# A change to a kernel

A Trainium2 kernel in Tile. Each change is traced through the code before it is run; then its result is given, and at the end why.

## The inputs

From the reference program:

~~~python
kernel_name = 'mk_sandwich_d1_jaxref_r4_7a4c79'
_drawn_inputs = setup_inputs
def setup_inputs(seed: int=0):
    np.random.seed(seed)
    _w = jnp.asarray
    def _L0_attn_setup():
        import jax, jax.numpy as jnp
        import numpy as np
        B, N, D = (8, 256, 256)
        H = 16
        HD = D // H
        key = jax.random.key(seed)
        ks = jax.random.split(key, 5)
        s = 0.02
        return {'x': jax.random.normal(ks[0], (B, N, D), dtype=jnp.float32), 'w_attn': jax.random.normal(ks[1], (D, 3 * D), dtype=jnp.float32) * s, 'b_attn': jnp.zeros((3 * D,), dtype=jnp.float32), 'w_proj': jax.random.normal(ks[2], (D, D), dtype=jnp.float32) * s, 'b_proj': jnp.zeros((D,), dtype=jnp.float32)}
    _L0_attn_in = _L0_attn_setup()
    def _L0_ffn_setup():
        import jax, jax.numpy as jnp
        import numpy as np
        D_IN, D_HID = (256, 1024)
        def _ternary(key, shape):
            return jax.random.randint(key, shape, -1, 2).astype(jnp.float32)
        def _tlin(x, w, s):
            return jnp.einsum('bsi,oi->bso', x, w) * s
        key = jax.random.key(seed)
        ks = jax.random.split(key, 12)
        inv = lambda fan: 1.0 / np.sqrt(fan).astype(np.float32)
        return {'x': jax.random.normal(ks[0], (4, 512, D_IN), dtype=jnp.float32), 'w1_w': _ternary(ks[1], (D_HID, D_IN)), 'w1_s': jax.random.uniform(ks[2], (D_HID,), dtype=jnp.float32) * inv(D_IN), 'w2_w': _ternary(ks[3], (D_HID, D_IN)), 'w2_s': jax.random.uniform(ks[4], (D_HID,), dtype=jnp.float32) * inv(D_IN), 'h1_w': _ternary(ks[5], (D_HID, D_HID)), 'h1_s': jax.random.uniform(ks[6], (D_HID,), dtype=jnp.float32) * inv(D_HID), 'h2_w': _ternary(ks[7], (D_HID, D_HID)), 'h2_s': jax.random.uniform(ks[8], (D_HID,), dtype=jnp.float32) * inv(D_HID), 'w3_w': _ternary(ks[9], (D_IN, D_HID)), 'w3_s': jax.random.uniform(ks[10], (D_IN,), dtype=jnp.float32) * inv(D_HID)}
    _L0_ffn_in = _L0_ffn_setup()
    _d = {'L0_attn_x': _L0_attn_in['x'], 'L0_attn_w_attn': _L0_attn_in['w_attn'], 'L0_attn_b_attn': _L0_attn_in['b_attn'], 'L0_attn_w_proj': _L0_attn_in['w_proj'], 'L0_attn_b_proj': _L0_attn_in['b_proj'], 'L0_ffn_w1_w': _L0_ffn_in['w1_w'], 'L0_ffn_w1_s': _L0_ffn_in['w1_s'], 'L0_ffn_w2_w': _L0_ffn_in['w2_w'], 'L0_ffn_w2_s': _L0_ffn_in['w2_s'], 'L0_ffn_h1_w': _L0_ffn_in['h1_w'], 'L0_ffn_h1_s': _L0_ffn_in['h1_s'], 'L0_ffn_h2_w': _L0_ffn_in['h2_w'], 'L0_ffn_h2_s': _L0_ffn_in['h2_s'], 'L0_ffn_w3_w': _L0_ffn_in['w3_w'], 'L0_ffn_w3_s': _L0_ffn_in['w3_s']}
    _x0 = _d['L0_attn_x']
    _d['L0_attn_x'] = jax.random.normal(jax.random.fold_in(jax.random.key(seed), 1), (1, 4096, 256), dtype=_x0.dtype)
    del _x0
    return _d
def setup_inputs(seed=0):
    import zlib
    import numpy as np
    out = dict(_drawn_inputs(seed))
    spreads = {'L0_attn_b_attn': (0.0, 0.1), 'L0_attn_b_proj': (0.0, 0.1)}
    factors = {}
    for name, (base, spread) in spreads.items():
        noise = np.random.default_rng([zlib.crc32(name.encode()), seed]).standard_normal(out[name].shape)
        drawn = base * np.exp(spread * noise) if base else spread * noise
        out[name] = jnp.asarray(drawn.astype(out[name].dtype))
    for name, factor in factors.items():
        out[name] = (out[name] * factor).astype(out[name].dtype)
    return out
~~~

## The kernel

This version passes the check below. Parts that the changes do not touch are left out, as marked.

~~~python
from collections import deque
from contextlib import ExitStack
from itertools import chain, cycle, product
import concourse.bass as bass
import concourse.tile as tile
from concourse import mybir
from concourse._compat import with_exitstack
from concourse.masks import make_identity
F32 = mybir.dt.float32
F32R = mybir.dt.float32r
AF = mybir.ActivationFunctionType
ALU = mybir.AluOpType
AX = mybir.AxisListType
PSUM = bass.MemoryType.PSUM
P = 128
QB = 512
NT = QB // P
NEG = -1.0e30
EPS = 1e-5
# ... lines 20 to 25 stand in the diff
    BESIDE, PE, ACT, HEAD, HALF = "beside", "pe", "act", "head", "half"
    def __init__(self, beside=lambda: None):
        self.work = deque()
# ... lines 29 to 35 stand in the diff
            self.beside()
            done = next(gen, False)
        return done
    def add(self, name, gen, size, products=0):
        self.work.append([name, gen, size, True, products])
    def run(self, job):
        job[2] = max(job[2] - 1, 0)
        job[4] -= job[3] == self.PE
        job[3] = self.piece(job[1])
        if job[3] is False:
            self.work.remove(job)
        return job[3] is not False
    def step(self):
        while self.work:
            job = self.open or self.work[0]
            more = self.run(job)
            self.open = job if job[3] == self.HALF else None
            if more:
                return
    def pace(self, left):
        for _ in range(-(-sum(size for _, _, size, *_ in self.work) // left)):
            self.step()
    def beat(self, slack, places):
        crowded = sum(job[4] for job in self.work) > places
        acts = min(slack + 1, 3) if slack else int(crowded)
        clear = True
        for job in list(self.work):
            if job[3] == self.ACT:
                while acts and job[3] == self.ACT:
                    acts -= 1
                    self.run(job)
            elif job[3] == self.PE:
                if clear and (slack or crowded):
                    self.run(job)
                    slack = crowded = 0
# ... lines 71 to 92 stand in the diff
            self.step()
@with_exitstack
def sandwich_kernel(
    ctx: ExitStack,
    tc: tile.TileContext,
    x: bass.AP,
    w_attn: bass.AP,
    b_attn: bass.AP,
    w_proj: bass.AP,
    b_proj: bass.AP,
    w1: bass.AP,
    w1_s: bass.AP,
    w2: bass.AP,
    w2_s: bass.AP,
    h1: bass.AP,
    h1_s: bass.AP,
    h2: bass.AP,
    h2_s: bass.AP,
    w3: bass.AP,
    w3_s: bass.AP,
    out: bass.AP,
):
    nc = tc.nc
    S, D = x.shape
    F = w1.shape[1]
    H = 16
    HD = D // H
    HW = 32
    VW = HD + 1
    G = H // 4
    NB = S // QB
    DC = D // P
    FC = F // P
    SCALE = HD ** -0.5
    const = ctx.enter_context(tc.tile_pool(name="const", bufs=1))
    lent = []
    xpool = ctx.enter_context(tc.tile_pool(name="xpool", bufs=3))
    scratch = ctx.enter_context(
        tc.tile_pool(name="scratch", bufs=1, space=bass.MemoryType.DRAM)
    )
    stat = ctx.enter_context(tc.tile_pool(name="stat", bufs=3))
    def rows(src, j):
        return src[j * QB : (j + 1) * QB, :].rearrange("(t p) d -> p t d", p=P)
    def load_block(j, src=x):
        t = xpool.tile([P, NT, D], F32, tag="x", name=f"x{j}")
        nc.sync.dma_start(out=t, in_=rows(src, j))
        return t
    x1 = [
        scratch.tile([QB, D], F32, tag=f"x1_{j}", name=f"x1_{j}") for j in range(NB)
    ]
    xb = {j: load_block(j) for j in range(2)}
    flag = ctx.enter_context(tc.tile_pool(name="flag", bufs=1)).tile(
# ... lines 145 to 151 stand in the diff
        key: scratch.tile(list(src.shape), F32, tag=f"r_{key}", name=f"r_{key}")
        for key, src in sources.items()
    }
    ident = const.tile([P, P], F32, tag="ident", name="ident")
    make_identity(nc, ident)
    nc.vector.tensor_reduce(
        other, ident.rearrange("p (h e) -> p e h", e=HW)[:, HD, :], AX.X, ALU.add
    )
    nc.vector.tensor_scalar(other, other, -1.0, 1.0, ALU.mult, ALU.add)
    neghalf = const.tile([P, NT], F32, tag="neghalf", name="neghalf")
    nc.gpsimd.memset(neghalf, -0.5)
    def layernorm_stats(src, mv, t):
        st = stat.tile([P, nc.vector.BN_STATS_DIM], F32, tag="bn", name="bn")
        nc.vector.bn_stats(st, src)
        nc.vector.bn_aggr(mv[:, t, :], st)
    def mean_of(src, mv, t):
        lent.append(True)
        junk = const.tile([P, D], F32, tag="junk", name="junk")
        nc.scalar.activation(
            junk, src, AF.Identity, scale=-1.0 / D, accum_out=mv[:, t, 0:1]
        )
    def spread_of(src, mv, t):
# ... lines 174 to 178 left out
    def rstd_of(mv):
        ve = stat.tile([P, NT], F32, tag="ve", name="ve")
        nc.gpsimd.tensor_scalar(ve, mv[:, :, 1], 1.0 / D, EPS, ALU.mult, ALU.add)
        rstd = stat.tile([P, NT], F32, tag="rstd", name="rstd")
        nc.gpsimd.tensor_tensor(rstd, ve, neghalf, ALU.pow)
        return rstd
    def shift_and_scale(dst, src, mv, rstd, t, engine):
        engine.tensor_scalar(
            dst, src, mv[:, t, 0:1], rstd[:, t : t + 1], ALU.add, ALU.mult
        )
    def layernorm_rstd(mv):
        n = mv.shape[1]
        ve = stat.tile([P, n], F32, tag=f"ve{n}", name="ve")
        nc.vector.tensor_scalar_add(ve, mv[:, :, 1], EPS)
        rstd = stat.tile([P, n], F32, tag=f"rstd{n}", name="rstd")
# ... lines 194 to 208 left out
    for key, at in (("h1", 0), ("h2", FC)):
# ... lines 210 to 217 left out
    weighed = [scratch.tile([G, P, QB], F32, tag=f"av_{j}", name=f"avd_{j}") for j in range(NB)]
    inverse = [scratch.tile([H, QB], F32, tag=f"inv_{j}", name=f"invd_{j}") for j in range(NB)]
    PREP, PROJECT, NORM = 26, 28, 12
    def project(j, room):
        last = j == NB - 1
        xj = room.block(j)
        nc.sync.dma_start(out=xj, in_=rows(x, j))
        sums = stat.tile([P, H * QB // P], F32, tag="sums", name=f"sums_{j}")
        heads = weighed[j].rearrange("g (h e) n -> (g h) e n", e=HW)
        nc.sync.dma_start(out=sums, in_=heads[:, HD, :].rearrange("h (a n) -> h a n", a=8))
        for _ in range(5 if 1 < j < NB - 1 else 3):
            yield True
        if not last:
            nc.vector.tensor_reduce(least[:, j : j + 1], sums, AX.X, ALU.min)
        nc.vector.tensor_scalar(sums, sums, 1.0e-30, None, ALU.max)
        nc.vector.reciprocal(sums, sums)
        yield Background.HEAD
        nc.sync.dma_start(out=inverse[j].rearrange("h (a n) -> (h a) n", a=8), in_=sums)
        oT, inv = room.features(j)
        for c in range(DC):
            mine = slice(8 * c, 8 * (c + 1))
            nc.sync.dma_start(out=oT[:, c, :], in_=heads[mine, 0:HD, :])
            nc.sync.dma_start(
                out=inv[:, c, :],
                in_=inverse[j][mine, None, :].to_broadcast([8, HD, QB]),
            )
        for _ in range(4):
# ... lines 245 to 249 left out
        yield Background.PE
        y = room.tokens(j)
        mv = stat.tile([P, NT, 2], F32, tag="mv", name=f"mvy_{j}")
        for half in range(0, NT, 2):
            ps = room.bank(f"py_{j}_{half}").rearrange("p (t f) -> p t f", t=2)
            for t in range(2):
                for c in range(DC):
                    mark = room.within(DC * t + c, c > 0)
# ... lines 258 to 266 left out
            if last:
                nc.vector.tensor_tensor(
# ... lines 269 to 271 left out
                    ALU.add,
# ... lines 273 to 275 left out
            else:
                lent.append(True)
                nc.scalar.copy(y[:, half : half + 2, :], ps)
                nc.gpsimd.tensor_tensor(
# ... lines 280 to 282 left out
                    ALU.add,
                )
            yield Background.PE if half < NT - 2 else Background.ACT
        if not last:
            for t in range(NT):
                mean_of(y[:, t, :], mv, t)
                yield Background.ACT
                spread_of(y[:, t, :], mv, t)
                yield Background.ACT if t < NT - 1 else True
        rstd = (layernorm_rstd if last else rstd_of)(mv)
        for t in range(NT):
            (normalize if last else shift_and_scale)(
                y[:, t, :], y[:, t, :], mv, rstd, t, nc.gpsimd
            )
            nc.gpsimd.tensor_tensor(y[:, t, :], y[:, t, :], xj[:, t, :], ALU.add)
# ... lines 298 to 300 left out
    def norm_block(j, room, done, early=None):
# ... lines 302 to 308 left out
        mv = stat.tile([P, NT, 2], F32, tag="mv", name=f"mvf_{j}")
# ... lines 310 to 313 left out
        xh = room.tokens(j)
# ... lines 315 to 319 left out
        pts = room.banks(f"ptf_{j}")
# ... lines 321 to 327 left out
    ALL_ENGINES = {
        mybir.EngineType.PE,
# ... lines 330 to 342 left out
    def attention(shared):
        xT0, W = [], {}
        if not shared:
            xb.clear()
            xb.update({j: load_block(j) for j in range(2)})
        with ExitStack() as actx:
# ... lines 349 to 351 left out
            wk1 = actx.enter_context(tc.tile_pool(name="wk1", bufs=1))
            qp = actx.enter_context(tc.tile_pool(name="qp", bufs=2 if shared else 3))
            if shared:
                top = actx.enter_context(tc.tile_pool(name="top", bufs=2))
            ep = actx.enter_context(tc.tile_pool(name="ep", bufs=7 if shared else 5))
            ps_s = actx.enter_context(
                tc.tile_pool(name="ps_s", bufs=3 if shared else 2, space=PSUM)
            )
            ps_av = actx.enter_context(tc.tile_pool(name="ps_av", bufs=1, space=PSUM))
            ps_m = actx.enter_context(
                tc.tile_pool(name="ps_m", bufs=1 if shared else 3, space=PSUM)
            )
            def bank(name):
                return ps_m.tile([P, 512], F32, tag="m", name=name)
            def two_banks(name):
                return ps_s.tile([P, 2, QB], F32, tag="s", name=name)
            class Room:
                def within(self, n, fine=False):
                    if shared:
                        return Background.HALF if n else Background.BESIDE
                    return None if fine else Background.BESIDE
                def bank(self, name):
                    return bank(name) if shared else two_banks(name)[:, 0, :]
                def banks(self, name):
                    if shared:
                        both = two_banks(name)
                        return [both[:, c, :] for c in range(DC)]
                    return [self.bank(f"{name}_{c}") for c in range(DC)]
                def block(self, j):
                    return xpool.tile([P, NT, D], F32, tag="x", name=f"x{j}")
                def features(self, j):
                    places = ((wk1, "o"), (const, "xT0l") if shared else (wk1, "T"))
# ... lines 384 to 397 left out
            def constants():
                two = aw.tile([P, 2], F32, tag="two", name="two")
                nc.vector.tensor_reduce(
                    two,
                    ident.rearrange("p (i pr e) -> p pr i e", i=2, pr=2)[:, :, :, 0:2],
                    AX.XY,
                    ALU.add,
# ... lines 405 to 412 left out
                nc.gpsimd.affine_select(
# ... lines 414 to 418 left out
                    pattern=[[-1, P]],
# ... lines 420 to 422 left out
            ones, identr, mask = (None,) * 3 if shared else constants()
# ... lines 424 to 426 left out
            lag = LAG + shared
            halves_of = {
                (s, j): scratch.tile([H, 2, 2, HD, QB], F32, tag=f"{s}_{j}", name=f"{s}_{j}")
                for s in "kq"
                for j in range(NB)
            }
            def features(j, s, c, engine):
                i = "qk".index(s)
                ps = room.bank(f"p{s}_{j}_{c}")
                cuts = 2 if shared else 1
                for n, (cut, d) in enumerate(product(range(cuts), range(DC))):
                    yield room.within(n)
# ... lines 439 to 459 left out
                for half, part in enumerate((hi, lo)):
                    for d in range(2):
                        at = (d, half) if i else (half, d)
                        queue = nc.gpsimd if shared and j < 2 and half else nc.sync
                        queue.dma_start(
                            out=halves_of[s, j][8 * c : 8 * (c + 1), at[0], at[1]], in_=part
                        )
                stored.add((s, j, c))
# ... lines 468 to 480 left out
            chunks = [(n, c) for n in range(G * NB) for c in range(n // G + 1)]
            RING = 2 * NB
            kT, asked = {}, [0]
            def keys(n, c):
                for pr in range(2):
                    kT[n, c, pr] = load_rows(
                        f"k{asked[0] % RING}_{pr}", f"k{n}_{c}_{pr}", "k", c, 4 * (n % G) + 2 * pr
                    )
                asked[0] += 1
            def ask(n, kt):
                while asked[0] < len(chunks) and chunks[asked[0]][0] <= n + (1 if shared else 2):
                    if asked[0] >= RING and chunks[asked[0] - RING] >= (n, (kt - 1) // NT):
                        return
                    if n >= 2 * G and kt % 2:
                        return
                    keys(*chunks[asked[0]])
                    if n >= 2 * G:
                        return
            xTs, stored = {}, set()
            def prep(j, engine=nc.gpsimd):
# ... lines 501 to 503 left out
                yield Background.ACT
                mv = stat.tile([P, NT, 2], F32, tag="mv", name=f"mv_{j}")
                ahead = j < 2
                for t in range(NT):
                    if ahead:
                        layernorm_stats(xj[:, t, :], mv, t)
                    else:
                        mean_of(xj[:, t, :], mv, t)
                        yield Background.ACT
                        spread_of(xj[:, t, :], mv, t)
                    yield Background.ACT if t < NT - 1 else True
                v_j = kv.tile([P, NT, H * VW + HD], F32, tag=f"v{j}", name=f"v{j}")
                vb.append(v_j)
                nc.gpsimd.memset(v_j[:, :, H * VW :], 0.0)
                v_heads = v_j[:, :, 0 : H * VW].rearrange("p t (h e) -> p t h e", e=VW)
                nc.gpsimd.memset(v_heads[:, :, :, HD:VW], 1.0)
# ... lines 520 to 527 left out
                yield Background.PE
                xT = xTs[j] = wk1.tile([P, DC, QB], F32, tag="T", name=f"xT_{j}")
                for c in range(DC):
                    ps = room.bank(f"pt_{j}_{c}")
                    for t in range(NT):
                        if shared and t == NT // 2:
                            yield Background.HALF
# ... lines 535 to 539 left out
                    if shared or c == DC - 1:
                        yield Background.PE
                halver = nc.vector if shared and ahead else engine
                for c in range(DC):
                    for s in "kq":
                        yield from features(j, s, c, halver)
                        yield Background.PE
                for half in range(0, NT, 2):
                    ps = room.bank(f"pv_{j}_{half}").rearrange("p (t f) -> p t f", t=2)
                    for t in range(2):
                        for c in range(DC):
                            mark = room.within(DC * t + c, c > 0)
# ... lines 552 to 561 left out
                    nc.scalar.copy(
                        v_heads[:, half : half + 2, :, 0:HD],
                        ps.rearrange("p t (h d) -> p t h d", d=HD),
                    )
                    yield Background.PE if half < NT - 2 else True
            def maxima(j, g):
                mcol = mcols[g % 2]
                neg = stat.tile([P, NT, 4], F32, tag="neg", name=f"neg_{j}_{g}")
                for t in range(NT):
                    mx = stat.tile([P, 4, NB], F32, tag="mx", name=f"mx_{j}_{g}_{t}")
# ... lines 572 to 574 left out
            class MaxUnit:
                def __init__(self, j, g, t, c, pr, n, mx, neg, mcol):
                    self.at = j, g, t, c, pr
                    self.n, self.mx, self.neg, self.mcol = n, mx, neg, mcol
                    self.ps = {h: bank(f"pm_{j}_{g}_{t}_{c}_{h}") for h in (2 * pr, 2 * pr + 1)}
                    self.diagonal = c == j
                def products(self):
                    j, g, t, c, pr = self.at
                    n = self.n
                    for i, ps in enumerate(self.ps.values()):
                        r = slice(i * P // 2, (i + 1) * P // 2)
                        nc.tensor.matmul(
                            ps[:, 0:n],
                            lhsT=qT[j, g][pr][r, t * P : (t + 1) * P],
                            rhs=kT[G * j + g, c, pr][r, 0:n],
# ... lines 590 to 592 left out
                def finish(self, hold=False):
                    j, g, t, c, pr = self.at
                    n = self.n
                    heads = list(self.ps.items())
                    if hold:
                        h, ps = heads.pop(0)
# ... lines 599 to 602 left out
                        heads.append((h, held))
                    for h, ps in heads:
# ... lines 605 to 615 left out
                        if not self.diagonal:
                            nc.vector.tensor_reduce(
                                self.mx[:, h, c : c + 1], ps[:, 0:n], AX.X, ALU.max
                            )
                            continue
                        nc.vector.tensor_tensor_reduce(
# ... lines 622 to 626 left out
                            op0=ALU.add,
# ... lines 628 to 633 left out
                    nc.vector.tensor_reduce(
                        neg[:, t, :], self.mx[:, :, 0 : j + 1], AX.X, ALU.max, negate=True
# ... lines 636 to 638 left out
                    high = stat.tile([P, NT, 4], F32R, tag="high", name=f"high_{j}_{g}")
                    nc.vector.tensor_copy(high, neg)
                    col = mcol.rearrange("p t (i pr e) -> p t pr i e", i=2, pr=2)
                    by_pair = [a.rearrange("p t (pr i) -> p t pr i", pr=2) for a in (neg, high)]
                    nc.vector.tensor_copy(col[:, :, :, :, 0], by_pair[1])
                    nc.vector.tensor_tensor(col[:, :, :, :, 1], *by_pair, ALU.subtract)
                    return True
                def to_rows(self):
                    j, g = self.at[:2]
                    ps = two_banks(f"pmt_{j}_{g}")[:, 0, :]
# ... lines 649 to 660 left out
            class ScoreUnit:
                def __init__(self, j, g, kt, pr, alone=False):
                    self.at = j, g, kt, pr
                    c, tt = divmod(kt, NT)
                    self.k = kT[G * j + g, c, pr][:, tt * P : (tt + 1) * P]
# ... lines 666 to 668 left out
                    if alone:
                        self.ps = [bank(f"{name}_{i}") for i in range(2)]
# ... lines 671 to 674 left out
                def products(self):
# ... lines 676 to 686 left out
                def finish(self):
                    j, g, kt, pr = self.at
                    q0 = self.q0
                    e = ep.tile([P, 2, QB], F32, tag="e", name=f"e_{j}_{g}_{kt}_{pr}")
                    at = 0
                    for ps in self.sources:
                        n = ps.shape[1]
                        nc.scalar.activation(
                            e[:, at : at + n, q0:],
                            ps[:, :, q0:],
                            AF.Exp,
                        )
                        at += n
                    if self.diagonal:
                        at = e[:, :, q0 : q0 + P]
                        nc.gpsimd.affine_select(
                            out=at,
                            in_=at,
                            compare_op=ALU.is_ge,
                            fill=0.0,
                            base=0,
                            pattern=[[0, 2], [1, P]],
                            channel_multiplier=-1,
                        )
                    return e
            class SharedUnit:
                def __init__(self, j, g, at, places):
                    self.at, self.places = (j, g), places
                    self.both = two_banks(f"s_{j}_{g}_{at}")
                    self.e = None
                def products(self):
                    j, g = self.at
                    for kt, pr, col, n in self.places:
                        c, tt = divmod(kt, NT)
                        for i in range(2):
                            r = slice(i * P // 2, (i + 1) * P // 2)
                            nc.tensor.matmul(
                                self.both[:, i, col : col + n],
                                lhsT=kT[G * j + g, c, pr][r, tt * P : (tt + 1) * P],
# ... lines 726 to 729 left out
                def maximum(self):
                    nc.vector.tensor_reduce(
                        next(columns), self.both.rearrange("p a n -> p (a n)"), AX.X, ALU.max
                    )
                def finish(self):
                    j, g = self.at
                    e = self.e = ep.tile([P, 2, QB], F32, tag="e", name=f"e_{self.both.name}")
                    nc.scalar.activation(e, self.both, AF.Exp, bias=shifts[j])
                    diagonal = [place for place in self.places if place[0] >= NT * j]
                    blocks = e.rearrange("p a (b n) -> p (a b) n", n=P)
                    for kt, pr, col, n in diagonal:
                        if pr and len(diagonal) == 2 and n == 2 * P:
                            continue
                        here = blocks[:, col // P :: 2 if n == 2 * P else NT, :]
                        nc.gpsimd.affine_select(
                            out=here,
                            in_=here,
                            compare_op=ALU.is_ge,
                            fill=0.0,
                            base=0,
                            pattern=[[0, here.shape[1]], [1, P]],
                            channel_multiplier=-1,
                        )
# ... lines 753 to 755 left out
                    yield (
                        [[(kt, pr, 0, QB)] for pr in range(2)],
                        [(kt, QB, lambda es, h: es[h // 2][:, h % 2, :])],
                    )
                yield (
                    [[(whole + 1, pr, 0, 3 * P), (whole + 3, pr, 3 * P, P)] for pr in range(2)],
                    [
                        (whole + 1, 3 * P, lambda es, h: es[h // 2][:, h % 2, 0 : 3 * P]),
                        (whole + 3, P, lambda es, h: es[h // 2][:, h % 2, 3 * P :]),
                    ],
                )
                yield (
                    [[(whole + 2, pr, 2 * pr * P, 2 * P) for pr in range(2)]],
                    [
                        (
                            whole + 2,
                            2 * P,
                            lambda es, h: es[0][:, h % 2, h // 2 * 2 * P : (h // 2 + 1) * 2 * P],
                        )
                    ],
                )
            def width(j):
                return 2 * NT * j + 5
# ... lines 779 to 785 stand in the diff
                    if not self.queue or self.queue[0][0] > now:
# ... lines 787 to 795 stand in the diff
                        settled = shared and (j, g) == items[-1] and kt == NT * j - 1
                        for h in range(4):
                            o = (4 * g + h) * VW
                            nc.tensor.matmul(
                                self.av[h * HW : (h + 1) * HW, QB - n :],
                                lhsT=vb[kt // NT][:, kt % NT, o : o + HW],
                                rhs=of(es, h),
                                start=(kt == 0 or kt == self.again),
                                stop=(kt == final or settled),
                            )
                    if settled:
                        self.part = wk1.tile([P, QB], F32, tag="av_sb", name=f"part_{j}_{g}")
# ... lines 808 to 816 stand in the diff
                        if self.part is None:
                            av_sb = wk1.tile([P, QB], F32, tag="av_sb", name=f"av_sb_{j}_{g}")
                            lent.append(True)
                            nc.scalar.copy(av_sb, self.av)
                        else:
                            av_sb = self.part
# ... lines 823 to 836 stand in the diff
                    for n, tag in ((2, "run"), (NB, "within"), (1, "close"), (1, "some"))
                )
                nc.gpsimd.memset(run, -3.0e38)
            PW = 256
            fit = aw.tile([P, PW], F32, tag="fit", name="fit")
            nc.gpsimd.memset(fit, 1.0)
            def halve_weights():
                places = [
                    (key, (slice(c * P, (c + 1) * P), slice(o, o + PW)))
                    for key, src in sources.items()
                    for c in range(src.shape[0] // P)
                    for o in range(0, src.shape[1], PW)
                ]
                loaded, done = deque(), deque()
                def load(key, at):
                    w = wk2.tile([P, PW], F32, tag="wc", name="wc")
                    nc.sync.dma_start(out=w, in_=sources[key][at])
                    loaded.append(w)
                def store():
                    key, at, hi = done.popleft()
                    nc.sync.dma_start(out=rounded[key][at], in_=hi.bitcast(F32))
                load(*places[0])
                yield True
                for n, (key, at) in enumerate(places):
                    if done:
                        store()
                    if n + 1 < len(places):
                        load(*places[n + 1])
                    w = loaded.popleft()
                    hi = wk2.tile([P, PW], F32R, tag="wh", name="wh")
                    nc.gpsimd.tensor_copy(hi, w)
                    nc.gpsimd.tensor_tensor(w, w, hi, ALU.subtract)
                    nc.gpsimd.tensor_scalar(w, w, 0.0, None, ALU.is_equal)
                    nc.gpsimd.tensor_tensor(fit, fit, w, ALU.mult)
                    done.append((key, at, hi))
                    yield True
                store()
            def rise_of(at, cols, name):
                rise = stat.tile([P, cols.shape[1]], F32, tag="rise", name=name)
                nc.vector.tensor_scalar(
                    rise, cols, shifts[at], RISE, ALU.add, ALU.is_le
                )
                nc.vector.tensor_reduce(within[:, at : at + 1], rise, AX.X, ALU.min)
# ... lines 880 to 891 stand in the diff
                good = stat.tile([P, 2], F32, tag="good", name="good")
                nc.vector.tensor_reduce(good[:, 0:1], fit, AX.X, ALU.min)
                nc.vector.tensor_reduce(good[:, 1:2], within, AX.X, ALU.min)
                nc.vector.tensor_tensor(good[:, 1:2], good[:, 1:2], close, ALU.mult)
                ps = two_banks("pgood")[0:1, 0, 0:2]
                nc.tensor.matmul(ps, lhsT=neghalf[:, 0:1], rhs=good, start=True, stop=True)
                nc.vector.tensor_scalar(flag, ps, -0.5 * P, None, ALU.is_gt)
            bg = Background((lambda: None) if shared else (lambda: unit_beside()))
            halving = halve_weights()
            actx.enter_context(tc.manual_schedule(engines=ALL_ENGINES))
            room = Room()
            def norm_first():
                xj = xb[0] = load_block(0, x1[0])
                for _ in range(3):
                    yield True
                yield Background.ACT
                mv = stat.tile([P, NT, 2], F32, tag="mv", name="mvf_0")
                for t in range(NT):
                    mean_of(xj[:, t, :], mv, t)
                    yield Background.ACT
                    spread_of(xj[:, t, :], mv, t)
                    yield Background.ACT if t < NT - 1 else True
                rstd = rstd_of(mv)
                xh = room.tokens(0)
# ... lines 916 to 919 left out
                yield Background.PE
# ... lines 921 to 924 left out
                for c in range(DC):
                    ps = room.bank(f"ptf_0_{c}")
                    for t in range(NT):
                        if t == NT // 2:
                            yield Background.HALF
# ... lines 930 to 936 left out
                    yield Background.PE if c < DC - 1 else True
# ... lines 938 to 945 left out
            items = [(j, g) for j in range(NB) for g in range(G)]
# ... lines 947 to 950 left out
            def issue(unit, **how):
                unit.products()
                done = unit.finish(**how)
# ... lines 954 to 960 left out
            def unit_beside():
                j, g = item
                if not begun_pair and 1 <= j < NB - 1 and g < G - 1 and len(ahead) < NT:
# ... lines 964 to 970 left out
            def biases():
                ps = two_banks("pb")[:, 0, 0:D]
# ... lines 973 to 980 left out
                nc.vector.tensor_tensor(bp, bp, ps, ALU.add)
            works = [prep(0, nc.vector), prep(1, nc.gpsimd)]
            for work in works:
                while bg.piece(work) != Background.PE:
                    pass
            nc.vector.tensor_scalar(bqk[:, 0:DC], bqk[:, 0:DC], SCALE, None, ALU.mult)
            while ("q", 0, 0) not in stored:
                bg.piece(works[0])
            for n in range(2):
                queries(*items[n])
                keys(*chunks[n])
            while bg.piece(works[0]) is not False:
                pass
            biases()
            if shared:
                bg.add(("prep", 1), works[1], PREP)
                bg.work[0][3] = Background.PE
                while ("k", 1, 0) not in stored:
                    bg.step()
            else:
                while bg.piece(works[1]) is not False:
                    pass
# ... lines 1003 to 1008 stand in the diff
                        bg.step()
# ... lines 1010 to 1015 stand in the diff
                    for key in ("w1", "w2"):
                        W[key] = weight_pieces(key, TAGS[key])
                        load_pieces(rounded[key], W[key])
# ... lines 1019 to 1027 stand in the diff
                    ask(n, p)
                    if (g, p) == (1, 2) and j + 2 < NB:
                        bg.add(("prep", j + 2), prep(j + 2), PREP)
                    if (g, p) == (0, 2) and j:
                        rise_of(j - 1, mxs[j - 1], f"rise_{j}")
                    units = [SharedUnit(j, g, f"{p}_{i}", at) for i, at in enumerate(shapes)]
                    for unit in units:
                        unit.products()
                        values.step(now)
                        now += 1
                        unit.maximum()
                        if n or p:
# ... lines 1040 to 1055 stand in the diff
                    values.step(now)
                    now += 1
                count_unfit()
            if not shared:
                while issued < first[1] + LEAD:
                    for args in next(stream):
                        issue(MaxUnit(*args))
                    issued += 1
                rows_of(now + 4)
                for n, (j, g) in enumerate(items):
                    if n + 2 < len(items):
                        queries(*items[n + 2])
                    if g == G - 1 and j < EARLY:
                        bg.finish(("prep", j + 2))
                    if g == 1 and j > EARLY:
                        bg.finish(("prep", j + 1))
                    if (j, g) == (NB - 1, G - 2):
                        bg.add(("norm", 0), norm_block(0, room, first_features), NORM)
                    item = j, g
                    if g == G - 1:
                        issued += len(ahead)
                        ahead.clear()
                    begun = issued
                    goal = min(first[min(n + 2, len(items))] + LEAD, first[-1])
                    for kt in range(count[n]):
                        ask(n, kt)
                        if (g, kt) == (0, 2) and j + 2 < NB:
                            bg.add(("prep", j + 2), prep(j + 2), PREP, 7)
                        due = begun + (goal - begun) * (kt + 1) // count[n] - issued
                        pairs = [next(stream) for _ in range(due)]
                        issued += due
# ... lines 1087 to 1103 left out
                        part = (kt, QB - q0, lambda es, h, q0=q0: es[h // 2][:, h % 2, q0:])
                        values.add(j, g, [part], es, now - 1)
                        rows_of(now)
                        if j < EARLY:
                            bg.pace(count[n] - kt + count[n] * max(G - 2 - g, 0))
                        else:
                            past = max(kt - NT * j, 0)
                            bg.beat(past, (NT - 1) * (G + 1 - g) - past)
# ... lines 1112 to 1115 left out
            bg.finish()
        return xT0, W
    def feed_forward(halves, xT0, W):
        parts = 2 if halves else 1
        with ExitStack() as fctx:
# ... lines 1121 to 1129 left out
            class Room:
                def within(self, n, fine=False):
                    return None if fine else Background.BESIDE
                def bank(self, name):
                    return ps_t.tile([P, QB], F32, tag="t", name=f"{name}_{parts}")
                def banks(self, name):
                    return [self.bank(f"{name}_{c}") for c in range(DC)]
# ... lines 1137 to 1148 left out
            room, bg = Room(), Background()
# ... lines 1150 to 1193 left out
            def linear(key, ocs, src, kc, name, late=0):
                banks = [ps_f.tile([P, QB], F32, tag="f", name=f"{name}_{oc}") for oc in ocs]
                ws = [weights(key, oc, kc) for oc in ocs]
                for cs in filter(len, (range(kc - late), range(kc - late, kc))):
                    for ps, w in zip(banks, ws):
                        for c in cs:
                            for i, part in enumerate(src):
                                nc.tensor.matmul(
                                    ps,
                                    lhsT=w[c],
                                    rhs=single(part[:, c, :]),
# ... lines 1205 to 1210 left out
            if not halves:
                xTs[0] = activations(DC, "xTf0")
                nc.vector.tensor_tensor(xTs[0][0], *xT0, ALU.add)
            due = []
            def leave(j, y, mv, ts, rstd):
                for i, t in enumerate(range(ts.start, ts.stop)):
# ... lines 1217 to 1220 left out
                    (nc.vector if (j, t) == (NB - 1, NT - 1) else nc.gpsimd).tensor_tensor(
                        y[:, t, :], y[:, t, :], xb[j][:, t, :], ALU.add
# ... lines 1223 to 1229 left out
            for j in range(NB):
                xT = xTs[j]
                ha = activations(FC, f"ha{parts}_{j}")
                if j + 1 < NB:
                    early = load_block(0, x1[j + 1])
                if j == 1:
                    bg.add("project", project(NB - 1, room), PROJECT)
                for oc in range(FC):
# ... lines 1238 to 1246 left out
                    bg.step()
                if j + 1 < NB:
                    norm = norm_block(j + 1, room, keep_features(j + 1), early)
                    bg.add("norm", norm, NORM)
                src = ha
                for layer, (key, sc) in enumerate((("h1", sh1), ("h2", sh2))):
# ... lines 1253 to 1260 left out
                    ):
# ... lines 1262 to 1264 left out
                        for _ in range(1 + (j == 1)):
                            bg.step()
                    src = hb
                bg.finish()
                y = f1.tile([P, NT, D], F32, tag="yf", name=f"yf{parts}_{j}")
                mv = stat.tile([P, NT, 2], F32, tag="mv", name=f"mvo{parts}_{j}")
                def outputs(ts, late=0):
                    banks = {t: ps_f.tile([P, QB], F32, tag="f", name=f"pyf{parts}_{j}_{t}") for t in ts}
                    for cs in filter(len, (range(FC - late), range(FC - late, FC))):
                        for t, ps in banks.items():
                            for c in cs:
                                for i, part in enumerate(src):
                                    nc.tensor.matmul(
                                        ps[:, 0:D],
                                        lhsT=single(part[:, c, t * P : (t + 1) * P]),
# ... lines 1280 to 1285 left out
                for t, ps in chain(outputs(range(2), 2), *(outputs([t]) for t in range(2, NT))):
                    nc.vector.tensor_tensor(y[:, t, :], ps[:, 0:D], s3, ALU.mult)
                    layernorm_stats(y[:, t, :], mv, t)
                    if j == NB - 1:
                        one = slice(t, t + 1)
                        due.append((j, y, mv, one, layernorm_rstd(mv[:, one, :])))
                        while len(due) > (t < NT - 1):
                            leave(*due.pop(0))
                if j < NB - 1:
# ... lines 1295 to 1331 left out
~~~

## The check

Each version is built for the chip and then run in the instruction-level simulator with its race detector on. The run must end, and the outputs must be finite and agree with the reference within bounds. A version can fail by a data race, a semaphore race, a deadlock, NaN or inf, wrong values, a read of memory that it has not written, or a refusal by the build. The simulator fills memory that was never written with NaN and refuses most reads of bytes that still belong to an earlier tile. Tile gives a tile its slot at its first write; tiles of one tag take their slots in the order in which the code first writes them, while other ready work may be reordered; a deadlock over slots is found when the kernel is built. The race detector takes semaphore waits and drains, with what follows from them, as order. Queue order serves between TensorE's matmuls and transposes, except in the row-tile case below; on another engine it does not order a compute instruction's write after an earlier compute instruction's read, whatever the distance. It also counts as data races, when nothing orders them, two engines on one PSUM bank and 32-partition quadrant, reads included; two matmuls from different row tiles of one tiling mode into one bank and quadrant; and two Pool instructions in which different Q7 cores both read or both write the same 16 partitions, the cores being counted from each operand's start partition. A wait on an engine's compute instruction covers its earlier compute instructions. Most reads of SBUF or PSUM bytes last written under another tensor's name are refused, padding included.

## Change 1, to the kernel above

~~~diff
--- before.py
+++ after.py
@@ -20,6 +20,7 @@
 LEAST = 2.0**-12
 RISE = 24.0
 LAG = 2
+PACE = ["2", "2", "2.", "2.", "11.11.."] + ["1.1.1.1."] + ["1.1.1.1.."] * 2
 EARLY = 2
 LEAD = 3
 class Background:
@@ -29,7 +30,7 @@
         self.beside = beside
         self.at = 0
         self.open = None
-        self.rested = 0
+        self.place = self.last = 0
     def piece(self, gen):
         done = next(gen, False)
         while done == self.BESIDE:
@@ -71,22 +72,27 @@
             elif clear or job[3] != self.HEAD:
                 self.run(job)
             clear = clear and not job[4]
-    def even(self, products, every, acts, rest):
+    def even(self, pattern, acts):
         self.at += 1
-        pe = 0 if self.at % every or self.at < self.rested else products
-        act = self.at % acts == 1 % acts
+        due = pattern[self.place]
+        pe, rest = (0, True) if due == "." else (int(due), False)
+        ready = any(job[3] in (self.PE, self.HALF) for job in self.work)
+        act = (rest or not ready or "." not in pattern) and self.at - self.last >= acts
+        if rest or ready:
+            self.place = (self.place + 1) % len(pattern)
         for job in list(self.work):
             if job[3] in (self.PE, self.HALF):
                 while pe and job[3] in (self.PE, self.HALF) and self.open in (None, job):
                     pe -= 1
                     self.run(job)
                     self.open = job if job[3] == self.HALF else None
-                    if rest and not self.open:
-                        pe, act, self.rested = 0, False, self.at + rest
+                    if not self.open:
+                        pe, self.place = 0, len(pattern.rstrip(".")) % len(pattern)
             elif job[3] != self.ACT:
                 self.run(job)
             elif act:
                 act = False
+                self.last = self.at
                 self.run(job)
     def finish(self, name=None):
         while self.work and (name is None or any(w[0] == name for w in self.work)):
@@ -145,7 +151,8 @@
         [1, 2], mybir.dt.int32, tag="flag", name="flag"
     )
     checks = ctx.enter_context(tc.tile_pool(name="checks", bufs=1))
-    least = checks.tile([P, NB - 1 + G], F32, tag="least", name="least")
+    least = checks.tile([P, NB + 1], F32, tag="least", name="least")
+    nc.gpsimd.memset(least[:, NB - 1 : NB], 1.0)
     other = checks.tile([P, 1], F32, tag="other", name="other")
     sources = {"w1": w1, "w2": w2, "h1": h1, "h2": h2, "w3": w3}
     rounded = {
@@ -779,7 +786,7 @@
             class Values:
                 def __init__(self):
                     self.queue = deque()
-                    self.av = self.part = self.again = self.sums = None
+                    self.av = self.part = self.again = None
                 def add(self, j, g, parts, es, now):
                     self.queue.append((now + lag, j, g, parts, es))
                 def step(self, now):
@@ -787,9 +794,6 @@
                         return
                     _, j, g, parts, es = self.queue.popleft()
                     final = NT * j + NT - 1 - shared
-                    if self.sums:
-                        nc.vector.tensor_reduce(*self.sums, AX.X, ALU.min)
-                        self.sums = None
                     if self.av is None:
                         self.av = ps_av.tile([P, QB], F32, tag="av", name=f"av_{j}_{g}")
                     for kt, n, of in parts:
@@ -808,9 +812,8 @@
                         nc.vector.tensor_copy(self.part, self.av)
                         self.av, self.again = bank(f"av_{j}_{g}_rest"), kt + 1
                         nc.vector.tensor_reduce(least[:, -1:], self.part, AX.X, ALU.min)
-                        nc.vector.tensor_reduce(close, least[:, NB - 1 :], AX.X, ALU.min)
-                        nc.vector.tensor_tensor(close, close, other, ALU.max)
-                        nc.vector.tensor_reduce(some, least[:, 0 : NB - 1], AX.X, ALU.min)
+                        nc.vector.tensor_tensor(close, least[:, NB:], other, ALU.max)
+                        nc.vector.tensor_reduce(some, least[:, 0:NB], AX.X, ALU.min)
                         nc.vector.tensor_tensor(close, close, some, ALU.min)
                         nc.vector.tensor_scalar(close, close, LEAST, None, ALU.is_ge)
                     if kt == final:
@@ -823,14 +826,26 @@
                             nc.vector.tensor_tensor(av_sb, av_sb, self.av, ALU.add)
                         self.av = None
                         nc.sync.dma_start(out=weighed[j][g], in_=av_sb)
-                        if shared and j == NB - 1 and g < G - 1:
-                            self.sums = least[:, NB - 1 + g : NB + g], av_sb
                         if g == G - 1 and j < NB - 1:
                             bg.add(("project", j), project(j, room), PROJECT, 2)
             if not shared:
                 mcols = [aw.tile([P, NT, P], F32R, tag=f"mcol{i}", name=f"mcol{i}") for i in range(2)]
                 for mcol in mcols:
                     nc.gpsimd.memset(mcol.bitcast(F32), 0.0)
+            def sums_last():
+                for _ in range(4):
+                    yield True
+                n = 4 * (G - 1)
+                sums = stat.tile([P, H * QB // P], F32, tag="sums", name="sums_last")
+                heads = weighed[NB - 1].rearrange("g (h e) n -> (g h) e n", e=HW)
+                nc.sync.dma_start(
+                    out=sums[0 : 8 * n], in_=heads[0:n, HD, :].rearrange("h (a n) -> h a n", a=8)
+                )
+                for _ in range(4):
+                    yield True
+                nc.vector.tensor_reduce(
+                    least[0 : 8 * n, NB - 1 : NB], sums[0 : 8 * n], AX.X, ALU.min
+                )
             if shared:
                 run, within, close, some = (
                     aw.tile([P, n], F32, tag=tag, name=tag)
@@ -880,12 +895,16 @@
             def next_shift(j):
                 nc.vector.tensor_reduce(run[:, 1:2], mxs[j][:, 0 : (G - 1) * width(j)], AX.X, ALU.max)
                 nc.vector.tensor_reduce(run[:, 0:1], run, AX.X, ALU.max)
-                spread(run[:, 0:1], j + 1)
-            def spread(col, j):
-                ps = two_banks(f"pshift_{j}")[:, 0, 0:P]
+                yield Background.PE
+                ps = room.bank(f"pshift_{j + 1}")[:, 0:P]
+                spread(run[:, 0:1], ps)
+                yield True
+                shift_of(ps, j + 1)
+            def spread(col, ps):
                 nc.tensor.matmul(
                     ps, lhsT=col.to_broadcast([P, P]), rhs=ident, start=True, stop=True
                 )
+            def shift_of(ps, j):
                 shifts[j] = aw.tile([P, 1], F32, tag=f"shift{j}", name=f"shift{j}")
                 nc.vector.tensor_reduce(shifts[j], ps, AX.X, ALU.max, negate=True)
             def count_unfit():
@@ -1003,6 +1022,7 @@
             mxs = {}
             for n, (j, g) in enumerate(items) if shared else ():
                 if g == 0:
+                    bg.finish(("shift", j))
                     bg.finish(("prep", j))
                 if g == G - 1 and j + 1 < NB:
                     while ("q", j + 1, DC - 1) not in stored:
@@ -1010,6 +1030,7 @@
                 if n + 1 < len(items) and items[n + 1] not in qT:
                     queries(*items[n + 1])
                 if g == 0:
+                    bg.place = 0
                     mxs[j] = top.tile([P, G * width(j)], F32, tag="mx", name=f"mx_{j}")
                     columns = iter(mxs[j][:, i : i + 1] for i in range(G * width(j)))
                 if (j, g) == (NB - 2, G - 1):
@@ -1019,9 +1040,9 @@
                 if (j, g) == (NB - 1, G - 2):
                     for _ in halving:
                         pass
-                    bg.finish(("project", NB - 2))
                     bg.add(("norm", 0), norm_first(), NORM)
                 if (j, g) == (NB - 1, G - 1):
+                    bg.add(("sums", j), sums_last(), 9)
                     W["h1"] = weight_pieces("h1", TAGS["h1"])
                     load_pieces(rounded["h1"], W["h1"])
                 for p, (shapes, parts) in enumerate(steps(j)):
@@ -1040,16 +1061,18 @@
                             unit.finish()
                     if not n and not p:
                         nc.vector.tensor_reduce(run[:, 0:1], mxs[0][:, 0:2], AX.X, ALU.max)
-                        spread(run[:, 0:1], 0)
+                        ps = two_banks("pshift_0")[:, 0, 0:P]
+                        spread(run[:, 0:1], ps)
+                        shift_of(ps, 0)
                         for unit in units:
                             unit.finish()
                     values.add(j, g, parts, [unit.e for unit in units], now - 1)
-                    if j < 2 or p < NT * j:
-                        bg.even(1 + (j < 3), 1 + (j == 2), (1, 1, 2, 2, 3, 3, 3, 2)[j], 3 * (j > 2))
+                    if j < 3 or p < NT * j:
+                        bg.even(PACE[j], (1, 1, 2, 2, 2, 3, 3, 2)[j])
                     if j > 0 and p % 4 == 2 and p < NT * j:
                         next(halving, None)
                 if g == G - 2 and j + 1 < NB:
-                    next_shift(j)
+                    bg.work.appendleft([("shift", j + 1), next_shift(j), 3, True, 0])
             if shared:
                 rise_of(NB - 1, mxs[NB - 1], "rise_last")
                 while len(values.queue) > 1:
~~~

### Trace

1. The diff, in order.
- `PACE`: one pattern per j, eight entries (5+1+2). `Background.__init__` swaps `rested` for `place`/`last`.
- `even(pattern, acts)`: new PE and ACT pacing, which moves code order of background work on the one-slot tag "m".
- `least`: [P, 9] instead of [P, 11]; Pool memset of column 7.
- `Values`: `self.sums` removed; `close` and `some` read other columns.
- `sums_last`: new generator, DRAM `weighed[7]` into stat tag "sums", then `least[0:96, 7:8]`.
- `next_shift`: now a generator; bank from `room.bank` (ps_m "m") instead of ps_s "s". `spread` and `shift_of` are split.
- Main loop: `finish(("shift", j))`, `bg.place = 0`, the `finish(("project", NB - 2))` removed, "sums" job added, `even` also for all p at j=2, shift job put at the left of the queue.

2. Do pattern indices stay in range? For "2", `place` is (0+1)%1=0 and the close gives 1%1=0. For "2." the close gives 1, for "11.11.." 5, for "1.1.1.1." 7, for "1.1.1.1.." 7. `bg.place = 0` at g==0 precedes each change of pattern. The printed lines show no other user of `rested`, and the only printed call of `even` has the new arguments.

3. Is every column of `least` written before it is read? Columns 0..6 come from `least[:, j : j + 1]` in `project(j)`, j<7. Column 7 has the memset on all 128 partitions, then the reduce on 0:96. Column 8 is `least[:, -1:]`, written just before `least[:, NB:]` is read. `close`, `least[:, NB:]` and `other` are all [P,1], and `some` reads 0:8. Project(6) enters the queue when the last part of (6,3) is consumed, about p=1 of (7,0). Its state is True for five yields, so its reduce comes near p=6, far before the settled branch in (7,3). The removed finish was not needed for that column.

4. Shapes of `sums_last`: n = 12. `heads[0:12, 16, :]` is [12,512], split to [12,8,64]; `sums[0:96]` is [96,64]. Both have 6144 elements, in the same form that `project` uses with 16 heads. The tile has the full shape of its tag. The reduce reads only 0:96 and starts at partition 0 on both sides.

5. Could that DMA be coded before `weighed[7][2]` is written? There are 29 two-unit steps plus one of 2 units and one of 1, 31 in all. Let the last unit of (7,2) step at T. Its part has `now-1` = T and lag 3, so T+3. Item (7,3) steps at T+1, T+2 in p=0 and T+3 in p=1, so the final part and its DMA are coded in p=1. The job runs once per `even`: yields at p=0..3, DMA at p=4, reduce at p=8. The DRAM read therefore follows all three writes in code, and the tile dependency supplies the wait.

6. Is that reduce coded before `some`? Settled is the part kt=27, consumed around p=28. The reduce is at p=8. The value is right also: head sums of groups 0..2 come straight from DRAM rows 16 of each 32, partitions 96..127 hold 1.0, and group 3 is in column 8 masked by `other`, which is 0 on the sum rows and 1 elsewhere.

7. Shift job and the one slot of ps_m. The matmul writes `pshift` in one run and `shift_of` reads it in the next. Could another job take tag "m" between? If so, its first matmul would wait on a reader coded later. `appendleft` makes the shift job first. After the matmul the job is at True with `open` None, so `if not self.open: pe, self.place = 0` leaves no PE run for others in that `even`. In the next `even` the shift job is visited first and runs `shift_of`. In `step`, `self.open or self.work[0]` also picks it.

8. What if prep stands at HALF when shift reaches PE? `self.open in (None, job)` refuses the shift until the open bank is closed; `step` runs the open job first. The slot is not taken from within a group.

9. Is `shifts[j]` there in time? `bg.finish(("shift", j))` at g==0 matches the name ("shift", j+1) of the previous j. j=0 sets it directly before `unit.finish()`. The columns read, 0:(G-1)*width(j), were all written by `maximum()` before the job was added. `run` has no other writer after start. `room` is assigned before the generator body runs.

10. Removed `finish(("project", NB - 2))`. Does project(6) overlap norm_first on the same tags? Project(6) costs about 5+1+4 runs and a few unseen, two groups of four products at 9 evens each (18), then eight ACT runs at spacing 2 (16), about 50 in all. From (7,0) p=1 to the end of (7,1) are 55 evens. A small spill is possible. norm_first then spends 4 evens on leads and 16 on ACT runs before `room.tokens(0)`, and its ACT runs come after those of project in list order. Two "x" blocks out of three slots and two "mv" out of three suffice. The lines that place tokens are left out; the order by count keeps project's `y` reads first.

11. The settled branch takes `bank(..._rest)` from tag "m". Is norm_first at HALF then? That would be a deadlock: its later matmuls would stand behind one that waits for its bank. norm_first needs about 4+16 evens, a few more, then two groups of two pieces (about 10), so some 35. From (7,2) p=0 to (7,3) p=27 there are 56. Even after ten evens of spill it ends before p=27.

12. Backlog earlier. Prep has two short groups (2 runs) and six long ones (4 runs); project has two long ones. At j=4: 64 evens, patterns of 7 per long group, 8×7+2×4 = 64. At j=5: 80 evens against 8×8+2×4 = 72. At j=6: 96, with a residual of prep(7) about 63, project(5) 18, then its ACT runs about 24. Project(j-1) may leave ACT pieces for the next j. Does its oT in wk1 "o" then collide with project(j)'s? The reads of oT end with its products, done near even 81 of 96, while project(6) first writes "o" about seven evens into j=7. The margin is some 20 evens plus or minus what unseen yields add. This is an estimate, not a closed count. Forced steps at the q and prep deadlines run older jobs first.

13. j=2 now calls `even` for p=8..10. Those runs only issue background pieces after `values.add`; no slot other than "m" is held by the foreground there, and ps_av is separate. Nothing follows from it.

14. Operands: the Pool memset goes to SBUF; the matmul from `col.to_broadcast` and `ident` is unchanged, with output 128 columns in one bank. `shift_of` has one PSUM input on Vector. The [P,1] memset is ordered with Vector's later write by the tile dependency. `least` shrinks by 8 bytes, so space is no question.

15. Weighing: no printed line leads to a fault. The riskiest new access is the `pshift` bank held in the one-slot tag "m" across a yield, closed by `appendleft` with `if not self.open: pe, self.place = 0`. The remaining doubt is a slot deadlock from re-paced jobs (steps 10 to 12), where counts have margin but some yields are unseen. The forecast is that the version passes.

Verdict before the run: it passes the check (chance of passing: 79 in 100).

### Result

The version passed the check.

## Why change 1 passed

A near version deadlocked:

~~~text
DeadlockException: Deadlock detected!
Tile pv_2_2_1382 (needed by I-1383, InstMatmult from kernel.py::562) is waiting for a slot of tag 'm' of pool 'ps_m' (bufs=1); all of that tag's slots are held by pshift_2_1380.
Tile q0_2_1_1481 (needed by I-1482, InstDMACopy from kernel.py::478) is waiting for a slot of tag 'q0' of pool 'qp' (bufs=2); all of that tag's slots are held by q0_1_3_1074, q0_2_0_1298.
If the tiles on a line above must be live at the same time, raise bufs= for their tag or give some of them another tag.
  line 1352, in kernel: with tile.TileContext(nc) as tc:
~~~

From that version to this one:

~~~diff
--- before.py
+++ after.py
@@ -21,5 +21,5 @@
 RISE = 24.0
 LAG = 2
-PACE = ["2", "2", "2.", "2.", "11.11.."] + ["1.1.1.1.."] * 3
+PACE = ["2", "2", "2.", "2.", "11.11.."] + ["1.1.1.1."] + ["1.1.1.1.."] * 2
 EARLY = 2
 LEAD = 3
@@ -79,5 +79,4 @@
         ready = any(job[3] in (self.PE, self.HALF) for job in self.work)
         act = (rest or not ready or "." not in pattern) and self.at - self.last >= acts
-        ready = any(job[3] in (self.PE, self.HALF) for job in self.work)
         if rest or ready:
             self.place = (self.place + 1) % len(pattern)
@@ -88,6 +87,6 @@
                     self.run(job)
                     self.open = job if job[3] == self.HALF else None
-                    if not self.open and "1" in pattern:
-                        pe, self.place = 0, len(pattern) - 2
+                    if not self.open:
+                        pe, self.place = 0, len(pattern.rstrip(".")) % len(pattern)
             elif job[3] != self.ACT:
                 self.run(job)
~~~

The riskiest place is `ps_m`, whose single "m" slot now holds `pshift` from the matmul in `spread` until `shift_of`, one background run later. If another job takes a bank between them, its matmul waits for a reader coded later. Later score products queue behind it on TensorE, and `unit.maximum()` on Vector, coded ahead of `shift_of`, waits for those products. That circle is the likely full cycle; the message names only slots.

`appendleft` makes the shift job the first visited. After its matmul, `if not self.open:` sets `pe` to 0, so no other job gets a PE run in that `even`; the next `even` visits shift first and codes the reduce.

The near version zeroed `pe` only if `"1" in pattern`. At j=1 the pattern is "2": one PE run went to shift, and the one left went to prep(2). The message agrees: `pv_2_2` waits for tag 'm', held by `pshift_2`. The `q0` line is likely the jam's consequence, since the queries come behind it. The new `PACE[5]` does not bear on j=1, and the removed second `ready` line is inert.

The rule is slot order under Tile, shown by the message and the code. Before the change, `spread` and its reduce stood together on a `ps_s` bank, so nothing could come between them.

On a chip. No chip run of this version is shown, and a pass in the simulator leaves that open.

The trace in hindsight. The forecast was right. Step 7 decided it: it asked who could take "m" between matmul and reduce, and closed that with the two lines that matter; the near version's message bears it out. One number is off. Step 6: "consumed around p=28" should be p=29: the last unit of p=27 is at T, p=28 uses T+1 and T+2, and T+3 is the first unit of p=29. The reduce at p=8 still comes first. Step 13 is also loose in saying that the foreground holds no slot other than "m": at j=2 it holds "e" tiles in `ep` and the "av" bank across those `even` calls, and no printed foreground line takes "m" there. Its conclusion does not depend on this. The pass settles the slot doubts of steps 10 to 12 for this build. Those steps rested partly on estimates and on left-out yields and the left-out token-placing lines.

To carry over. When a PSUM tile from a one-slot tag is written in one generator run and read in the next, check that the scheduler can give no other job a bank of that tag between the two, for every pacing pattern, including those with a spare run after the write.
